# A change to a kernel

A Trainium2 kernel in raw Bass. Each change is traced through the code before it is run; then its result is given, and at the end why.

## The inputs

From the reference program:

~~~python
kernel_name = 'mk_flamingo_gated_d2_seqx_r8_5d0f57'
~~~

The reference program's inputs, by name, type and shape:

~~~text
x: float32 [8, 256, 128]
ctx_1024: float32 [8, 256, 128]
g_xattn: float32 [2]
g_ffn: float32 [2]
L0_xattn_Wq: float32 [128, 128]
L0_xattn_Wk: float32 [128, 128]
L0_xattn_Wv: float32 [128, 128]
L0_ffn_wqkv: float32 [2, 128, 1536]
L0_ffn_q_scale: float32 [2, 64]
L0_ffn_k_scale: float32 [2, 64]
L0_ffn_wo: float32 [2, 512, 128]
L0_ffn_ln_g: float32 [2, 128]
L0_ffn_ln_b: float32 [2, 128]
L0_ffn_w1: float32 [2, 128, 682]
L0_ffn_b1: float32 [2, 682]
L0_ffn_w2: float32 [2, 341, 128]
L0_ffn_b2: float32 [2, 128]
L1_xattn_Wq: float32 [128, 128]
L1_xattn_bq: float32 [128]
L1_xattn_Wk: float32 [128, 128]
L1_xattn_bk: float32 [128]
L1_xattn_Wv: float32 [128, 128]
L1_xattn_bv: float32 [128]
L1_xattn_Wo: float32 [128, 128]
L1_xattn_bo: float32 [128]
L1_ffn_Wr: float32 [128, 32]
L1_ffn_br: float32 [32]
L1_ffn_Wg_s: float32 [128, 64]
L1_ffn_bg_s: float32 [64]
L1_ffn_Wu_s: float32 [128, 64]
L1_ffn_bu_s: float32 [64]
L1_ffn_Wd_s: float32 [64, 128]
L1_ffn_bd_s: float32 [128]
L1_ffn_Wg: float32 [32, 128, 64]
L1_ffn_bg: float32 [32, 64]
L1_ffn_Wu: float32 [32, 128, 64]
L1_ffn_bu: float32 [32, 64]
L1_ffn_Wd: float32 [32, 64, 128]
L1_ffn_bd: float32 [32, 128]
~~~

## The kernel

This version passes the check below. Parts that the changes do not touch are left out, as marked.

~~~python
from contextlib import ExitStack
import numpy as np
import concourse.bass as bass
from concourse import mybir
F32 = mybir.dt.float32
BF16 = mybir.dt.bfloat16
ALU = mybir.AluOpType
ACT = mybir.ActivationFunctionType
AX_X = mybir.AxisListType.X
B, N, D = 8, 256, 128
NB = 2
TURNS = B // NB
TPB = N // 128
T = NB * TPB
TOK = T * 128
H, DH = 16, 8
SLOT = 64
LH, LD, WIN = 8, 64, 64
LAYERS = 2
INNER = LH * LD
HID = int(D * 4 * 2 / 3)
HCH = [(c, min(128, HID - c)) for c in range(0, HID, 128)]
E, I, TOPK = 32, 64, 8
PAIRS = E // 2
VS = 9 * 9
EPS = 1e-5
NEG = -1.0e30
C_ID, C_CAUSAL, C_ONES, C_MEAN, C_ROT = 0, 128, 256, 384, 512
ROTW = TPB * 2 * 2 * LD
C_ALL = C_ROT + ROTW
K_ID, K_MQ, K_MK, K_MAX, K_SEL = 0, 128, 320, 512, 512 + H * 128
K_ALL = K_SEL + PAIRS * 128
V_BG, V_BU = 0, PAIRS
V_LG, V_LB, V_B2 = 2 * PAIRS, 2 * PAIRS + LAYERS, 2 * PAIRS + 2 * LAYERS
V_B1 = V_B2 + LAYERS
V_BO = V_B1 + LAYERS * 2 * len(HCH)
V_BDS, V_BGS, V_BUS, V_ALL = V_BO + 1, V_BO + 2, V_BO + 3, V_BO + 4
def b1_column(layer, half, chunk):
    return V_B1 + chunk * 2 * LAYERS + 2 * layer + half
def shape_constants():
# ... lines 41 to 47 left out
    half = np.arange(0, LD, 2, dtype=np.float32)
# ... lines 49 to 69 left out
        for part in range(3):
            k[part * H + h, K_MAX + h * 128:K_MAX + h * 128 + 128] = -1
    for pr in range(PAIRS):
        for part in range(3):
# ... lines 74 to 77 left out
def flamingo(nc, a, out):
    with ExitStack() as ctx:
        def sb(name, shape, dt=F32):
            return ctx.enter_context(nc.sbuf_tensor(name, shape, dt))
        SET = 3
        turn_sems = []
        def sem(name):
            s = ctx.enter_context(nc.semaphore(name))
            turn_sems.append(s)
            return s
        bank = [ctx.enter_context(nc.psum_tensor(f"bank{i}", [128, 512], F32)) for i in range(8)]
        proj = (3, 4, 5, 6, 7, 2)
        ffb = ((5, 4, 3), (6, 7, 2))
        turn = (3, 4, 5, 6, 7, 5, 6, 4)
        ring, UNITS = ((0, 1, 6, 7), (0, 1, 7)), TPB * H // 2
        mring = (0, 1, 4, 5)
        def cols(b):
            return slice(N * b, N * b + N)
        def bbank(i):
            return bank[i][:, :].bitcast(BF16)
        cf = sb("cf", [128, C_ALL])
        cb = sb("cb", [128, K_ALL], BF16)
        ident, causal = cf[:, C_ID:C_ID + 128], cf[:, C_CAUSAL:C_CAUSAL + 128]
        ones, mean = cf[:, C_ONES:C_ONES + 128], cf[:, C_MEAN:C_MEAN + 128]
        identb = cb[:, K_ID:K_ID + 128]
# ... lines 103 to 109 left out
        w_2 = sb("w_2", [128, LAYERS, len(HCH), D])
# ... lines 111 to 117 left out
        vcol = sb("vcol", [128, V_ALL])
# ... lines 119 to 134 left out
        PT = sb("PT", [128, 4, 2, N])
# ... lines 136 to 138 left out
        order = nc.dram_tensor("order_dram", (NB, H, N, DH), F32, kind="Internal").ap()
# ... lines 140 to 157 left out
        arena = sb("arena", [128, 3 * 8 * INNER])
        arena2 = sb("arena2", [128, 4 * TOK])
        def part(at, cols, tile=arena):
            return tile[:, at:at + cols]
        def square(m):
            return qk_sq[:, m % 2, :] if m < 2 * T - 2 else (ln_c, ln_sq)[m % 2][:, :]
        w_raw = part(0, 384).rearrange("p (k n) -> p k n", k=3)
        vrow = arena[0:V_ALL, 512:640]
        stack = part(0, 2048).bitcast(BF16).rearrange("p (t h s) -> p t h s", t=T, h=H)
        kS = part(2048, 2048).bitcast(BF16).rearrange("p (a n) -> p a n", a=H // 2)
        part_f = part(4096, TOK)
        part_h, part_m, part_l = (part(4608 + 256 * n, 256).bitcast(BF16) for n in range(3))
        va = part(5376, 2 * T * 8 * VS).rearrange("p (t g x) -> p t g x", t=T, g=2)
        va_one = part(5376, 2 * T * 8 * VS).rearrange("p (t x) -> p t x", x=VS)[:, :, DH:DH + 1]
        qk, qk_c, qk_s = (part(4096 * n, 4096).rearrange("p (m h d) -> p m h d", m=2 * T, h=LH) for n in range(3))
        o_tok = part(8192, 2048).rearrange("p (t h d) -> p t h d", t=T, h=LH)
        oT = part(10240, 2048).rearrange("p (c n) -> p c n", c=4)
        gel, hid = (part(1536 * n, 1536).rearrange("p (c n) -> p c n", c=len(HCH)) for n in range(2))
        lkT = part(0, 2048, arena2).rearrange("p (c n) -> p c n", c=4)
        OUTER = H * DH * DH
        kf_min, kf_exp = part(10560, TOK), part(11072, TOK)
        kf, vc = kv_c[:, 0], kv_c[:, 1]
        outer = part(8192, T * OUTER).rearrange("p (t n) -> p t n", t=T)
        prod = part(4096, 2 * OUTER).rearrange("p (r n) -> p r n", r=2)
        qf, qf_min, qf_exp = (part(512 * n, TOK, arena2) for n in range(3))
        den, rden, nv, nvT, yC = ln_sq, ln_r, att, ln_c, ln_sq
        sg, up, hm = (part(1024 * n, 1024).rearrange("p (r n) -> p r n", r=2) for n in range(3))
# ... lines 185 to 195 left out
        for c, (c0, w) in enumerate(HCH):
# ... lines 197 to 261 left out
        s_pB = sem("s_pB")
        s_cB = sem("s_cB")
# ... lines 264 to 275 left out
        NSB = NB * (LH // 4 + LH // 2)
# ... lines 277 to 290 left out
        s_f1 = sem("s_f1")
        s_f2 = sem("s_f2")
        s_f3 = sem("s_f3")
        s_f4 = sem("s_f4")
# ... lines 295 to 299 left out
        s_ov = sem("s_ov")
        s_cs = sem("s_cs")
# ... lines 302 to 305 left out
        s_pr = sem("s_pr")
# ... lines 307 to 338 left out
        def flat(t):
            return t.rearrange("p t d -> p (t d)")
# ... lines 341 to 346 left out
            def load(turn):
                for src, dst in ((a["x"], x_tok), (a["ctx_1024"], c_tok)):
                    sp.dma_start(dst[:, :, :], src.rearrange("(i b) (t p) d -> i p (b t) d", b=NB, p=128)[turn])\
                      .then_inc(s_load, 16)
# ... lines 351 to 384 left out
        def _(pool):
# ... lines 386 to 390 left out
            with pool.Fori(0, TURNS) as it:
# ... lines 392 to 400 left out
                for l in range(LAYERS):
                    for m in range(2 * T):
# ... lines 403 to 410 left out
                        if m >= 2 * TPB:
# ... lines 412 to 414 left out
                            nc.gpsimd.tensor_tensor(square(m), raw, raw, ALU.mult).then_inc(s_s3, 1)
                pool.wait_ge(s_yB, NB * LAYERS)
                pool.wait_ge(s_kf, 1)
                for t in range(T):
                    nc.gpsimd.tensor_tensor(
                        outer[:, t, :].rearrange("p (h a d) -> p h a d", h=H, a=DH),
                        kf[:, t, :].rearrange("p (h a) -> p h a", h=H).unsqueeze(3).to_broadcast([128, H, DH, DH]),
                        vc[:, t, :].rearrange("p (h d) -> p h d", h=H).unsqueeze(2).to_broadcast([128, H, DH, DH]),
                        ALU.mult).then_inc(s_ov, 1)
                pool.wait_ge(s_xo, 1)
                pool.drain().then_inc(s_endG, 1)
        @block.tensor
        def _(pe):
# ... lines 428 to 430 left out
            for n in range(3):
                tr(bank[0][:, 128 * n:128 * n + 128], w_raw[:, n, :], ident)
            pe.wait_ge(s_biasW, 16 * len(bias_loads))
            tr(bank[1][:, 0:V_ALL], vrow[:, :], ident[0:V_ALL, 0:V_ALL]).then_inc(s_setT, 1)
            pe.wait_ge(s_set, SET)
            with pe.Fori(0, TURNS) as it:
                pe.wait_ge(s_go, it + 1)
                pe.sem_inc(s_seenP, 1)
                def mean_pe(src, b, to, ready, count):
                    pe.wait_ge(ready, count)
                    mm(bank[to][:, cols(b)], mean, src[:, cols(b)], start=True, stop=True).then_inc(s_mu, 1)
                def var_pe(stage, b, to):
                    pe.wait_ge(s_sq, NB * stage + b + 1)
                    mm(bank[to][:, cols(b)], mean, ln_sq[:, cols(b)], start=True, stop=True).then_inc(s_var, 1)
                def max_transposed(n, tiles, to):
                    pe.wait_ge(s_mp, 4 * n + 4)
                    for t in tiles:
                        last = tr(bbank(to)[0:3 * H, 128 * t:128 * t + 128],
                                  mx_p[:, t, :, :].rearrange("p a h -> p (a h)"), identb)
                    last.then_inc(s_mT, 1)
                    pe.wait_ge(s_mS, n + 1)
# ... lines 452 to 458 left out
                def context(n, w):
                    for t in range(T):
                        o = bank[2 + n][:, 128 * t:128 * t + 128]
                        last = mm(o, cT[:, 128 * t:128 * t + 128], w, start=True, stop=n < 2)
                        if n >= 2:
                            last = mm(o, ones[0:1, :], row[0:1, 128 * (n - 1):128 * n], start=False, stop=True)
                    last.then_inc(s_pj, 1)
# ... lines 466 to 472 left out
                def stack_transposed(n):
                    for t in range(T):
                        pe.wait_ge(s_st, 1 if n == 0 else 2 + t // TPB)
                        if n == 0 and t == 1:
                            pe.wait_ge(s_pe, 3)
                        if n == 1:
                            pe.wait_ge((s_stD, s_stK)[t % 2], t // 2 + 1)
                        for p in range(H // 2):
                            last = tr(bbank(2 + t)[:, 128 * p:128 * p + 128],
                                      stack[:, t, 2 * p:2 * p + 2, :].rearrange("p h s -> p (h s)"), identb)
                        last.then_inc(s_stT, 1)
# ... lines 484 to 491 left out
                def scores_A(n, to, before):
                    t, p = n // (H // 2), n % (H // 2)
                    pe.wait_ge(s_stA, t + 1)
                    if before > 0:
                        pe.wait_ge(s_mA, before)
                    for e in range(2):
                        last = mm(bank[to][:, 256 * e:256 * e + 256],
                                  qS[:, e, p, 128 * t:128 * t + 128],
                                  kS[:, p, N * (t // TPB):N * (t // TPB) + N], start=True, stop=True)
                    last.then_inc(s_sA, 1)
# ... lines 502 to 506 left out
                def score_A(n):
                    bb, p, kt = n // H, n % H // 2, n % 2
                    if n >= 3:
                        pe.wait_ge(s_eA, n - 2)
                    o = bank[3 + n % 3]
                    k0 = N * bb + 128 * kt
                    for e in range(2):
                        h = 2 * p + e
                        mm(o[:, N * e:N * e + N], cb[0:3 * H, K_MAX + 128 * h:K_MAX + 128 * h + 128],
                           mxT[:, N * bb:N * bb + N], start=(e == 0), stop=False, skip_group_check=True)
                    mm(o[:, :], kS[:, p, k0:k0 + 128], qS[:, :, p, N * bb:N * bb + N], start=False, stop=True,
                       skip_group_check=True).then_inc(s_zA, 1)
                def value_A(n):
                    bb, p, kt = n // H, n % H // 2, n % 2
                    pe.wait_ge(s_eA, n + 1)
                    g = p // 4
                    for e in range(2):
                        h8 = (2 * p + e) % 8
                        last = mm(bank[6 + bb][0:72, N * g:N * g + N],
                                  va[:, TPB * bb + kt, g, 72 * h8:72 * h8 + 72],
                                  PT[:, n % 4, e, 0:N], start=(p % 4 == 0 and kt == 0 and e == 0),
                                  stop=(p % 4 == 3 and kt == 1 and e == 1))
                    last.then_inc(s_oA, 1)
                def back_A(bb):
                    pe.wait_ge(s_rA, bb + 1)
                    for t in range(TPB):
                        for g in range(2):
                            last = tr(bank[1 + bb][:, 72 * (2 * t + g):72 * (2 * t + g) + 72],
                                      oraw[0:72, bb, N * g + 128 * t:N * g + 128 * t + 128], ident[0:72, 0:72])
                    last.then_inc(s_tA, 1)
                def result_A(bb):
                    pe.wait_ge((s_rdA0, s_rdA1)[bb], 16)
                    for t in range(TPB * bb, TPB * bb + TPB):
                        last = tr(bank[bb][:, 128 * t:128 * t + 128], x_tok[:, t, :], ident)
                    last.then_inc(s_yA, 1)
                LAG = 2
# ... lines 543 to 558 left out
                back_A(1)
                pe.wait_ge(s_localW, 16 * len(local_loads))
                def project(l, t):
                    pe.wait_ge(s_hh, 2 * NB * l + t // TPB + 1)
                    for part in range(3):
                        n = 3 * t + part
                        if l == 0 and n == 5:
                            pe.wait_ge(s_nA, NB)
                        if n >= 6:
                            pe.wait_ge(s_cB, l * 3 * T + n - 5)
                        mm(bank[proj[n % 6]][:, :], hT[:, :, :].rearrange("p b n -> p (b n)")[:, 128 * t:128 * t + 128],
                           w_qkv[:, l, INNER * part:INNER * part + INNER], start=True, stop=True).then_inc(s_pB, 1)
                hflat = hT[:, :, :].rearrange("p b n -> p (b n)")
                for l in range(LAYERS):
                    for t in range(T - 1):
                        if l == 0 and t == TPB:
                            result_A(1)
                            mean_pe(xT, 1, 1, s_src, NB + 2)
                            var_pe(1, 1, 1)
                        project(l, t)
                    def turned(m):
                        pe.wait_ge(s_rn, l * 2 * T + m + 1)
                        if m < 3:
                            pe.wait_ge(s_cB, l * 3 * T + m + 7)
                        for p in range(4):
                            last = tr(bank[turn[m]][:, 128 * p:128 * p + 128],
                                      qk_c[:, m, 2 * p:2 * p + 2, :].rearrange("p h d -> p (h d)"), ident)
                        last.then_inc(s_tB, 1)
# ... lines 587 to 619 left out
                    def value_B(g):
                        bb, p = g // (LH // 2), g % (LH // 2)
                        pe.wait_ge(s_eB, l * NB * LH + 2 * g + 2)
                        if g >= 2:
                            pe.wait_ge(s_rB, l * NB * LH // 2 + g - 1)
                        P = [PT[:, (2 * g + kt) % 4, :, :].rearrange("p a b -> p (a b)") for kt in range(2)]
                        for e in range(2):
                            o, h = bank[g % 2][0:LD + 1, N * e:N * e + N], 2 * p + e
                            mm(o[:, 0:192], lv[:, TPB * bb, h, :], P[0][:, 192 * e:192 * e + 192], start=True, stop=True)
                            last = mm(o[:, 128:256], lv[:, TPB * bb + 1, h, :], P[1][:, 128 * e:128 * e + 128],
                                      start=False, stop=True, skip_group_check=True)
                        last.then_inc(s_oB, 1)
                    def back_B(g):
                        base = l * NB * LH // 2
                        pe.wait_ge(s_rB, base + g + 1)
                        if g >= 2:
                            pe.wait_ge(s_nB, base + g - 1)
                        for t in range(TPB):
                            for e in range(2):
                                k = 2 * t + e
                                last = tr(bank[2 + g % 2][:, (LD + 1) * k:(LD + 1) * k + LD + 1],
                                          oraw[0:LD + 1, g % 2, N * e + 128 * t:N * e + 128 * t + 128],
                                          ident[0:LD + 1, 0:LD + 1])
                        last.then_inc(s_vB, 1)
                    def o_turned(t):
                        pe.wait_ge(s_nB, l * groups + (t // TPB + 1) * LH // 2)
                        for p in range(4):
                            last = tr(bank[6 + t % 2][:, 128 * p:128 * p + 128],
                                      o_tok[:, t, 2 * p:2 * p + 2, :].rearrange("p h d -> p (h d)"), ident)
                        last.then_inc(s_wB, 1)
                    def output(b):
                        pe.wait_ge(s_xB, l * T + TPB * (b + 1))
                        for c in range(4):
                            last = mm(bank[4 - 2 * b][:, cols(b)], w_o[:, l, c, :], oT[:, c, cols(b)], start=(c == 0), stop=(c == 3))
                        last.then_inc(s_yB, 1)
# ... lines 655 to 681 left out
                            if bb == 1 and g == g0 + 3:
                                var_pe(2 + l, 0, 4)
                    def hidden(b, c):
                        c0, w = HCH[c]
                        for half in range(2):
                            at = half * HID + c0
                            last = mm(bank[ffb[b][c]][0:w, N * half:N * half + N], w_1[:, l, at:at + w], nT[:, cols(b)],
                                      start=True, stop=True)
                        last.then_inc(s_f1, 1)
                    pe.wait_ge(s_af, NB * l + 1)
                    hidden(0, 0)
                    o_turned(2)
                    o_turned(3)
                    hidden(0, 1)
                    output(1)
                    hidden(0, 2)
                    mean_pe(hflat, 1, 1, s_hh, 2 * NB * l + NB + 2)
                    var_pe(2 + l, 1, 1)
                    pe.wait_ge(s_af, NB * l + 2)
                    for c in range(len(HCH)):
                        hidden(1, c)
                    for b in range(NB):
                        for c, (c0, w) in enumerate(HCH):
                            pe.wait_ge(s_f3, (NB * l + b) * len(HCH) + c + 1)
                            last = mm(bank[b][:, cols(b)], w_2[0:w, l, c, :], hid[0:w, c, cols(b)],
                                      start=(c == 0), stop=(c == len(HCH) - 1))
                        last.then_inc(s_f4, 1)
                def running(t):
                    pe.wait_ge(s_ov, t + 1)
                    if t >= 3:
                        pe.wait_ge(s_pr, 2 * (t - 2))
                    for half in range(2):
                        o = bank[2 + 2 * (t % 3) + half][:, :]
                        at = slice(512 * half, 512 * half + 512)
                        last = mm(o, causal, outer[:, t, at], start=True, stop=t % TPB == 0)
                        if t % TPB:
                            last = mm(o, ones, outer[:, t - 1, at], start=False, stop=True)
                        last.then_inc(s_cs, 1)
                running(0)
                for b in range(NB):
                    mean_pe(xT, b, b, s_src, 2 * NB + b + 1)
                running(1)
                for b in range(NB):
                    var_pe(4, b, b)
                running(2)
                for t in range(T):
                    pe.wait_ge(s_norm, 4 * NB + t // TPB + 1)
                    o = bank[0][:, 128 * t:128 * t + 128]
# ... lines 730 to 749 left out
                for b in range(NB):
                    var_pe(5, b, 4 + b)
                pe.wait_ge(s_expertW, 16 * len(expert_loads))
                for t in range(T):
                    pe.wait_ge(s_norm, 5 * NB + t // TPB + 1)
# ... lines 755 to 771 left out
                def weights(n):
                    mm(bank[4 + 3 * (n % 2)][:, :], cb[0:3 * E, K_SEL + 128 * n:K_SEL + 128 * n + 128],
                       wS[:, :], start=True, stop=True).then_inc(s_rp, 1)
                def down(n):
                    pe.wait_ge(s_hm, n + 1)
                    if n < PAIRS:
                        mm(bank[0][:, :], w_d[:, n, :], hm[:, n % 2, :], start=False, stop=False).then_inc(s_dn, 1)
                    else:
                        mm(bank[0][:, :], w_ds[:, :], hm[0:I, n % 2, :], start=False, stop=True).then_inc(s_dn, 1)
                gate_up(0)
                gate_up(1)
# ... lines 783 to 809 left out
        def _(act):
            A = nc.scalar.activation
            act.wait_ge(s_zero, 1)
            for dst, src in bias_loads:
                act.dma_start(dst, src).then_inc(s_biasW, 16)
            act.wait_ge(s_biasW, 16 * len(bias_loads))
            A(tg[:, :], gate[:, :], ACT.Tanh).then_inc(s_tanh, 1)
            act.wait_ge(s_set, SET)
            with act.Fori(0, TURNS) as it:
                act.wait_ge(s_go, it + 1)
                act.sem_inc(s_seenA, 1)
                def log_exp():
                    act.preload_act_table_set("natural_log_exp_and_others")
                def norm_act(stage, b, frm):
                    n = NB * stage + b + 1
                    act.wait_ge(s_var, n)
                    A(ln_r[:, cols(b)], bank[frm][:, cols(b)], ACT.Ln, bias=EPS).then_inc(s_lg, 1)
                    act.wait_ge(s_lg, n)
                    A(ln_r[:, cols(b)], ln_r[:, cols(b)], ACT.Exp, scale=-0.5).then_inc(s_rstd, 1)
                def max_act(n, at, frm):
                    act.wait_ge(s_mT, n + 1)
                    A(mxT[:, at], bbank(frm)[0:3 * H, at], ACT.Copy).then_inc(s_mS, 1)
                act.wait_ge(s_inT, 2)
                A(cT[:, :], bank[1][:, :], ACT.Copy).then_inc(s_cT, 1)
# ... lines 834 to 856 left out
                for n in range(NB * H):
# ... lines 858 to 862 left out
                    A(PT[:, n % 4, :, 0:N], bank[3 + n % 3][:, :].rearrange("p (e q) -> p e q", e=2), ACT.Exp,
                      scale=float(DH) ** -0.5).then_inc(s_eA, 1)
                    if n == 3:
                        act.wait_ge(s_km, 1)
# ... lines 867 to 873 left out
                for l in range(LAYERS):
                    def inverse(t):
                        act.wait_ge(s_sm, l * T + t + 1)
                        A(qk_lg[:, 2 * t:2 * t + 2, :], qk_ss[:, 2 * t:2 * t + 2, :], ACT.Ln, scale=2.0 ** 20)\
                            .then_inc(s_sl, 1)
                        act.wait_ge(s_sl, l * T + t + 1)
                        A(qk_in[:, 2 * t:2 * t + 2, :], qk_lg[:, 2 * t:2 * t + 2, :], ACT.Exp, scale=-0.5,
                          bias=float(10 * np.log(2.0))).then_inc(s_si, 1)
                    def projected(t):
                        for part in range(3):
# ... lines 884 to 899 left out
                    def out_of_psum(m):
                        act.wait_ge(s_tB, l * 2 * T + m + 1)
                        t, src = m // 2, bank[turn[m]]
                        v = src[:, :].rearrange("p (a n) -> p a n", a=4)
                        if m % 2:
                            A(lkT[:, :, 128 * t:128 * t + 128], v, ACT.Copy).then_inc(s_uB, 1)
                        else:
                            for e in range(2):
                                last = A(lqT[64 * e:64 * e + 64, e, :, 128 * t:128 * t + 128],
                                         v[64 * e:64 * e + 64], ACT.Copy)
                            last.then_inc(s_uB, 1)
                    base = l * NB * LH
                    def raw_B(g):
                        act.wait_ge(s_oB, base // 2 + g + 1)
                        if g >= 2:
                            act.wait_ge(s_vB, base // 2 + g - 1)
                        A(oraw[0:LD + 1, g % 2, :], bank[g % 2][0:LD + 1, :], ACT.Copy).then_inc(s_rB, 1)
                    def turned_out(t):
                        act.wait_ge(s_wB, l * T + t + 1)
                        A(oT[:, :, 128 * t:128 * t + 128], bank[6 + t % 2][:, :].rearrange("p (a n) -> p a n", a=4),
                          ACT.Copy).then_inc(s_xB, 1)
# ... lines 921 to 942 left out
                            A(PT[:, n % 4, :, :].rearrange("p a b -> p (a b)")[:, 0:2 * w], bank[5 + n % 3][:, 0:2 * w],
                              ACT.Exp, scale=8.0).then_inc(s_eB, 1)
                            if n >= n0 + 3 and n % 2:
                                raw_B((n - 3) // 2)
                            if bb == 0 and n in (1, 5):
                                inverse(TPB + n // 4)
                        if bb == 1:
                            norm_act(2 + l, 0, 4)
                        raw_B((n0 + LH) // 2 - 1)
                    turned_out(2)
                    turned_out(3)
                    norm_act(2 + l, 1, 1)
                    for b in range(NB):
                        for c, (c0, w) in enumerate(HCH):
                            v = b1_column(l, 1, c)
                            act.wait_ge(s_f1, (NB * l + b) * len(HCH) + c + 1)
                            A(gel[0:w, c, cols(b)], bank[ffb[b][c]][0:w, N:2 * N], ACT.Gelu, bias=vcol[0:w, v:v + 1])\
                                .then_inc(s_f2, 1)
                    log_exp()
                for b in range(NB):
                    norm_act(4, b, b)
                act.wait_ge(s_fm, 1)
                A(qf_exp[:, :], qf_min[:, :], ACT.Exp).then_inc(s_fe, 1)
                act.wait_ge(s_de, 1)
                A(rden[:, :], den[:, :], ACT.Ln, bias=1e-6).then_inc(s_dl, 1)
                act.wait_ge(s_dl, 1)
                A(rden[:, :], rden[:, :], ACT.Exp, scale=-1.0).then_inc(s_dr, 1)
# ... lines 970 to 994 left out
        def _(dve):
            V = nc.vector
# ... lines 997 to 1002 left out
            V.tensor_copy(flat(w_a), bank[0][:, 0:384])
            V.tensor_copy(vcol[:, :], bank[1][:, 0:V_ALL]).then_inc(s_set, 1)
            dve.wait_ge(s_const, 32)
            dve.wait_ge(s_biasW, 16 * len(bias_loads))
            h2 = LD // 2
            for l in range(LAYERS):
# ... lines 1009 to 1014 left out
            dve.wait_ge(s_tanh, 1)
            V.tensor_tensor(bog[:, :], vcol[:, V_BO:V_BO + 1], tg[:, 1:2], ALU.mult).then_inc(s_set, 1)
            dve.wait_ge(s_set, SET)
            with dve.Fori(0, TURNS) as it:
                dve.wait_ge(s_go, it + 1)
                dve.sem_inc(s_seenD, 1)
                def centred(stage, b, src, frm):
                    dve.wait_ge(s_mu, NB * stage + b + 1)
                    V.tensor_tensor(ln_c[:, cols(b)], src[:, cols(b)], bank[frm][:, cols(b)], ALU.subtract).then_inc(s_cen, 1)
                    dve.wait_ge(s_cen, NB * stage + b + 1)
                    V.tensor_tensor(ln_sq[:, cols(b)], ln_c[:, cols(b)], ln_c[:, cols(b)], ALU.mult).then_inc(s_sq, 1)
                def normal(stage, b, dst):
                    dve.wait_ge(s_rstd, NB * stage + b + 1)
                    V.tensor_tensor(dst[:, cols(b)], ln_c[:, cols(b)], ln_r[:, cols(b)], ALU.mult).then_inc(s_norm, 1)
                def split(n, src, hi, mid, lo, res, s, k0):
                    V.tensor_copy(hi, src).then_inc(s, 1)
                    dve.wait_ge(s, k0 + 1)
                    V.tensor_tensor(res, src, hi, ALU.subtract).then_inc(s, 1)
                    dve.wait_ge(s, k0 + 2)
                    V.tensor_copy(mid, res).then_inc(s, 1)
                    dve.wait_ge(s, k0 + 3)
                    V.tensor_tensor(lo, res, mid, ALU.subtract).then_inc(s, 1)
                    dve.wait_ge(s, k0 + 4)
                def split_stack(n, step, src, at, tiles):
                    split(0, src, part_h[:, at], part_m[:, at], part_l[:, at], part_f[:, at], s_sp, 4 * step)
                    st = stack[:, tiles, :, 0:48].rearrange("p t h (s d) -> p (t h) s d", d=DH)
                    parts = [p[:, at].rearrange("p (h d) -> p h d", d=DH) for p in (part_h, part_m, part_l)]
                    if n == 0:
                        order = (0, 1, 2, 0, 1, 0)
                    else:
                        dve.wait_ge(s_stT, T)
                        order = (0, 0, 0, 1, 1, 2)
                    for slot, part in enumerate(order):
                        last = V.tensor_copy(st[:, :, slot, :], parts[part])
                    last.then_inc(s_st, 1)
                def scaled(m, l):
                    dve.wait_ge(s_si, l * T + m // 2 + 1)
                    dve.wait_ge(s_ra, l * 2 * T + m + 1)
                    V.tensor_tensor(qk_c[:, m], qk_c[:, m], qk_in[:, m, :].unsqueeze(2).to_broadcast([128, LH, LD]),
                                    ALU.mult).then_inc(s_rn, 1)
                def max_split(n, ts):
                    split(n, mx[:, ts, :], mx_p[:, ts, 0, :], mx_p[:, ts, 1, :], mx_p[:, ts, 2, :], mx_r[:, ts, :],
                          s_mp, 4 * n)
# ... lines 1058 to 1073 left out
                def maxima_A(bb):
                    for n in range(UNITS * bb, UNITS * bb + UNITS):
                        t, p = n // (H // 2), n % (H // 2)
                        to = ring[bb][(n - UNITS * bb) % len(ring[bb])]
                        dve.wait_ge(s_sA, n + 1)
                        V.tensor_reduce(mx[:, t, 2 * p:2 * p + 2], bank[to][:, :].rearrange("p (e k) -> p e k", e=2),
                                        AX_X, ALU.max).then_inc(s_mA, 1)
                    dve.wait_ge(s_mA, UNITS * (bb + 1))
                    max_split(bb, slice(TPB * bb, TPB * bb + TPB))
# ... lines 1083 to 1085 left out
                V.scalar_tensor_tensor(out=flat(kf), in0=flat(kf), scalar=0.0, in1=kf_exp[:, :],
                                       op0=ALU.max, op1=ALU.add).then_inc(s_kf, 1)
                def quotient_A(bb):
                    dve.wait_ge(s_tA, bb + 1)
                    src = bank[1 + bb][:, 0:TPB * 144].rearrange("p (a x) -> p a x", x=9)
                    r = rsum[:, TPB * bb:TPB * bb + TPB, :].rearrange("p t h -> p (t h)").unsqueeze(2)
                    V.reciprocal(r, src[:, :, 8:9]).then_inc(s_qA, 1)
                    dve.wait_ge(s_qA, bb + 1)
                    V.tensor_tensor(att[:, TPB * bb:TPB * bb + TPB, :].rearrange("p t (h d) -> p (t h) d", d=DH),
                                    src[:, :, 0:8], r.to_broadcast([128, TPB * H, DH]), ALU.mult).then_inc(s_nA, 1)
                def shifted(b):
                    V.tensor_copy(hT[0:64, b, :], fT[0:64, cols(b)])
                    V.tensor_copy(hT[64:128, b, 1:N], fT[64:128, N * b:N * b + N - 1]).then_inc(s_hh, 1)
                def stream_A(bb):
                    dve.wait_ge(s_yA, bb + 1)
                    V.scalar_tensor_tensor(out=xT[:, cols(bb)], in0=bank[bb][:, cols(bb)], scalar=tg[:, 0:1],
                                           in1=xT[:, cols(bb)], op0=ALU.mult, op1=ALU.add).then_inc(s_src, 1)
                def normal_A(bb):
                    normal(1, bb, fT)
                    dve.wait_ge(s_norm, NB + bb + 1)
                    shifted(bb)
# ... lines 1107 to 1112 left out
                for l in range(LAYERS):
                    b2 = l * 2 * T
                    def rotated(m):
# ... lines 1116 to 1120 left out
                        V.tensor_reduce(qk_ss[:, m, :], square(m).rearrange("p (h d) -> p h d", h=LH),
                                        AX_X, ALU.add).then_inc(s_ss, 1)
                        if m % 2:
                            dve.wait_ge(s_ss, b2 + m + 1)
                            V.tensor_scalar(qk_ss[:, m - 1:m + 1, :], qk_ss[:, m - 1:m + 1, :], 1e-24, None, ALU.max)\
                             .then_inc(s_sm, 1)
                        tab = rot[:, l, t % TPB, m % 2, 0, :].unsqueeze(1).to_broadcast([128, LH, LD])
                        V.tensor_tensor(qk_c[:, m], qk[:, m], tab, ALU.mult).then_inc(s_rc, 1)
                        dve.wait_ge(s_rc, b2 + m + 1)
                        dve.wait_ge(s_rs, b2 + m + 1)
                        V.tensor_tensor(qk_c[:, m], qk_c[:, m], qk_s[:, m], ALU.add).then_inc(s_ra, 1)
                    def maxima(bb):
                        n = NSB // NB * bb
                        for t, per in ((0, 4), (1, 2)):
                            w = 128 + WIN * t
                            for h0 in range(0, LH, per):
                                dve.wait_ge(s_sB, l * NSB + n + 1)
                                V.tensor_reduce(mx[:, TPB * bb + t, h0:h0 + per],
                                                bank[mring[n % 4]][:, 0:w * per].rearrange("p (h k) -> p h k", h=per),
                                                AX_X, ALU.max).then_inc(s_mB, 1)
                                n += 1
                        dve.wait_ge(s_mB, l * NSB + n)
                        max_split(NB + NB * l + bb, slice(TPB * bb, TPB * bb + TPB))
                    def quotient_B(g):
                        k = l * NB * LH // 2 + g
                        bb, p = g // (LH // 2), g % (LH // 2)
                        dve.wait_ge(s_vB, k + 1)
                        src = bank[2 + g % 2][:, 0:4 * (LD + 1)].rearrange("p (t e x) -> p t e x", t=TPB, e=2)
                        r = rsum[:, TPB * bb:TPB * bb + TPB, 2 * p:2 * p + 2]
                        V.reciprocal(r.unsqueeze(3), src[:, :, :, LD:LD + 1]).then_inc(s_qB, 1)
                        dve.wait_ge(s_qB, k + 1)
                        V.tensor_tensor(o_tok[:, TPB * bb:TPB * bb + TPB, 2 * p:2 * p + 2, :], src[:, :, :, 0:LD],
                                        r.unsqueeze(3).to_broadcast([128, TPB, 2, LD]), ALU.mult).then_inc(s_nB, 1)
                    rotated(0)
                    rotated(1)
# ... lines 1156 to 1180 left out
                    maxima(1)
                    def normal_B(b):
                        normal(2 + l, b, nT)
                        dve.wait_ge(s_norm, NB * (2 + l) + b + 1)
                        V.tensor_scalar(nT[:, cols(b)], nT[:, cols(b)], vcol[:, V_LG + l:V_LG + l + 1],
                                        vcol[:, V_LB + l:V_LB + l + 1], ALU.mult, ALU.add).then_inc(s_af, 1)
                    def output_added(b):
                        dve.wait_ge(s_yB, NB * l + b + 1)
                        V.tensor_tensor(fT[:, cols(b)], fT[:, cols(b)], bank[4 - 2 * b][:, cols(b)], ALU.add).then_inc(s_zz, 1)
                        dve.wait_ge(s_zz, NB * l + b + 1)
                        shifted(b)
                    output_added(0)
                    quotient_B(4)
                    centred(2 + l, 0, hflat, 4)
                    quotient_B(5)
                    quotient_B(6)
                    normal_B(0)
                    quotient_B(7)
                    output_added(1)
                    centred(2 + l, 1, hflat, 1)
                    normal_B(1)
                    for b in range(NB):
                        for c, (c0, w) in enumerate(HCH):
                            dve.wait_ge(s_f2, (NB * l + b) * len(HCH) + c + 1)
                            v = b1_column(l, 0, c)
                            V.scalar_tensor_tensor(out=hid[0:w, c, cols(b)], in0=bank[ffb[b][c]][0:w, 0:N],
                                                   scalar=vcol[0:w, v:v + 1], in1=gel[0:w, c, cols(b)],
                                                   op0=ALU.add, op1=ALU.mult).then_inc(s_f3, 1)
                    for b in range(NB):
                        dve.wait_ge(s_f4, NB * l + b + 1)
                        V.scalar_tensor_tensor(out=fT[:, cols(b)], in0=bank[b][:, cols(b)],
                                               scalar=vcol[:, V_B2 + l:V_B2 + l + 1], in1=fT[:, cols(b)],
                                               op0=ALU.add, op1=ALU.add).then_inc(s_f5, 1)
                        dve.wait_ge(s_f5, NB * l + b + 1)
                        if l + 1 < LAYERS:
                            shifted(b)
                        else:
                            V.scalar_tensor_tensor(out=xT[:, cols(b)], in0=fT[:, cols(b)], scalar=tg[:, 2:3],
                                                   in1=xT[:, cols(b)], op0=ALU.mult, op1=ALU.add).then_inc(s_src, 1)
                for b in range(NB):
                    centred(4, b, xT, b)
                for b in range(NB):
                    normal(4, b, nT)
                dve.wait_ge(s_cq, 1)
                V.tensor_scalar(qf_min[:, :], bank[0][:, :], 0.0, None, ALU.min).then_inc(s_fm, 1)
                dve.wait_ge(s_fe, 1)
                V.scalar_tensor_tensor(out=qf[:, :], in0=bank[0][:, :], scalar=0.0, in1=qf_exp[:, :],
                                       op0=ALU.max, op1=ALU.add).then_inc(s_ff, 1)
                dve.wait_ge(s_ff, 1)
                def times_q(t):
                    for half in range(2):
                        dve.wait_ge(s_cs, 2 * t + half + 1)
                        q = qf[:, 128 * t + 64 * half:128 * t + 64 * half + 64].rearrange("p (h d) -> p h d", d=DH)
                        V.tensor_tensor(prod[:, t % 2, 512 * half:512 * half + 512].rearrange("p (h a d) -> p h a d", a=DH, d=DH),
                                        bank[2 + 2 * (t % 3) + half][:, :].rearrange("p (h a d) -> p h a d", a=DH, d=DH),
                                        q.unsqueeze(2).to_broadcast([128, H // 2, DH, DH]), ALU.mult).then_inc(s_pr, 1)
                def quotient(t):
                    dve.wait_ge(s_pr, 2 * t + 2)
                    V.tensor_reduce(nv[:, t, :], prod[:, t % 2, :].rearrange("p (a d) -> p a d", d=DH), AX_X, ALU.add)\
                     .then_inc(s_rd, 1)
                    dve.wait_ge(s_rd, t + 1)
                    if t == 0:
                        dve.wait_ge(s_nr, 2)
                    V.scalar_tensor_tensor(out=nv[:, t, :], in0=nv[:, t, :], scalar=-1.0,
                                           in1=rden[:, 128 * t:128 * t + 128], op0=ALU.mult, op1=ALU.mult)\
                     .then_inc(s_nn, 1)
                times_q(0)
                dve.wait_ge(s_zs, 1)
                V.tensor_tensor(den[:, :], qf[:, :], bank[1][:, :], ALU.mult).then_inc(s_de, 1)
                def stream_C(b):
                    dve.wait_ge(s_yc, b + 1)
                    V.tensor_scalar(yC[:, cols(b)], bank[1 + 6 * b][:, cols(b)], tg[:, 1:2], bog[:, :], ALU.mult, ALU.add)\
                     .then_inc(s_yd, 1)
                    dve.wait_ge(s_yd, b + 1)
                    V.tensor_tensor(xT[:, cols(b)], yC[:, cols(b)], xT[:, cols(b)], ALU.add).then_inc(s_src, 1)
                times_q(1)
                dve.wait_ge(s_dr, 1)
                V.scalar_tensor_tensor(out=den[:, :], in0=den[:, :], scalar=1e-6, in1=rden[:, :],
                                       op0=ALU.add, op1=ALU.mult).then_inc(s_nr, 1)
                dve.wait_ge(s_nr, 1)
                V.scalar_tensor_tensor(out=rden[:, :], in0=den[:, :], scalar=-2.0, in1=rden[:, :],
                                       op0=ALU.add, op1=ALU.mult).then_inc(s_nr, 1)
                quotient(0)
                times_q(2)
# ... lines 1265 to 1274 left out
                dve.wait_ge(s_le, 1)
                V.tensor_scalar(flat(r_1), flat(r_e), 1.0, None, ALU.add).then_inc(s_la, 1)
                dve.wait_ge(s_la, 1)
                V.reciprocal(flat(aff), flat(r_1)).then_inc(s_la, 1)
# ... lines 1279 to 1281 left out
                for t in range(T):
                    dve.wait_ge(s_tk, t + 1)
                    V.match_replace(rep[:, t, :], top[:, t, :], aff[:, t, :], -1.0).then_inc(s_tk, 1)
                V.tensor_reduce(tsum[:, :], top[:, :, :], AX_X, ALU.add).then_inc(s_tw, 1)
                dve.wait_ge(s_tw, 1)
                V.tensor_scalar(tsum[:, :], tsum[:, :], 1e-9, None, ALU.add).then_inc(s_tw, 1)
                dve.wait_ge(s_tw, 2)
                V.reciprocal(tinv[:, :], tsum[:, :]).then_inc(s_tw, 1)
                dve.wait_ge(s_tk, 2 * T)
                V.scalar_tensor_tensor(out=flat(w_m), in0=flat(rep), scalar=-1.0, in1=flat(aff),
                                       op0=ALU.is_equal, op1=ALU.mult).then_inc(s_tw, 1)
                dve.wait_ge(s_tw, 4)
                V.tensor_tensor(w_t[:, :, :], w_m[:, :, :], tinv[:, :].unsqueeze(2).to_broadcast([128, T, E]), ALU.mult)\
# ... lines 1295 to 1319 left out
                dve.wait_ge(s_y1, 1)
                V.tensor_tensor(xT[:, :], yD[:, :], xT[:, :], ALU.add).then_inc(s_x4, 1)
                dve.wait_ge(s_xo, 1)
                dve.drain().then_inc(s_endD, 1)
_OUT = ((B, N, D), "float32")
def kernel(**inputs):
# ... lines 1326 to 1333 left out
    for name, v in list(inputs.items()) + [("c_f32", c_f32), ("c_bf16", c_bf16.astype(_ml.bfloat16))]:
        v = _np.ascontiguousarray(v)
        arrays[f"in_{name}"] = v
        args[name] = nc.dram_tensor(f"in_{name}", v.shape, _mybir.dt.from_np(v.dtype), kind="ExternalInput").ap()
    shape, dtype = _OUT
    out = nc.dram_tensor("out_0", shape, _mybir.dt.from_np(_np.dtype(dtype)), kind="ExternalOutput").ap()
# ... lines 1340 to 1343 left out
~~~

## The check

Each version is built for the chip and then run in the instruction-level simulator with its race detector on. The run must end, and the outputs must be finite and agree with the reference within bounds. A version can fail by a data race, a semaphore race, a deadlock, NaN or inf, wrong values, a read of memory that it has not written, or a refusal by the build. The simulator fills memory that was never written with NaN and refuses most reads of bytes that still belong to an earlier tile.

## Change 1, to the kernel above

~~~diff
--- before.py
+++ after.py
@@ -90,6 +90,7 @@
         ffb = ((5, 4, 3), (6, 7, 2))
         turn = (3, 4, 5, 6, 7, 5, 6, 4)
         ring, UNITS = ((0, 1, 6, 7), (0, 1, 7)), TPB * H // 2
+        run = (4, 6, 2)
         mring = (0, 1, 4, 5)
         def cols(b):
             return slice(N * b, N * b + N)
@@ -568,9 +569,20 @@
                             pe.wait_ge(s_cB, l * 3 * T + n - 5)
                         mm(bank[proj[n % 6]][:, :], hT[:, :, :].rearrange("p b n -> p (b n)")[:, 128 * t:128 * t + 128],
                            w_qkv[:, l, INNER * part:INNER * part + INNER], start=True, stop=True).then_inc(s_pB, 1)
+                def running(t):
+                    pe.wait_ge(s_ov, t + 1)
+                    if t >= 3:
+                        pe.wait_ge(s_pr, 2 * (t - 2))
+                    for half in range(2):
+                        o = bank[run[t % 3] + half][:, :]
+                        at = slice(512 * half, 512 * half + 512)
+                        last = mm(o, causal, outer[:, t, at], start=True, stop=t % TPB == 0)
+                        if t % TPB:
+                            last = mm(o, ones, outer[:, t - 1, at], start=False, stop=True)
+                        last.then_inc(s_cs, 1)
                 hflat = hT[:, :, :].rearrange("p b n -> p (b n)")
                 for l in range(LAYERS):
-                    for t in range(T - 1):
+                    for t in range(0 if l == 0 else 1, T - 1):
                         if l == 0 and t == TPB:
                             result_A(1)
                             mean_pe(xT, 1, 1, s_src, NB + 2)
@@ -688,6 +700,12 @@
                             last = mm(bank[ffb[b][c]][0:w, N * half:N * half + N], w_1[:, l, at:at + w], nT[:, cols(b)],
                                       start=True, stop=True)
                         last.then_inc(s_f1, 1)
+                    def contracted(b):
+                        for c, (c0, w) in enumerate(HCH):
+                            pe.wait_ge(s_f3, (NB * l + b) * len(HCH) + c + 1)
+                            last = mm(bank[b][:, cols(b)], w_2[0:w, l, c, :], hid[0:w, c, cols(b)],
+                                      start=(c == 0), stop=(c == len(HCH) - 1))
+                        last.then_inc(s_f4, 1)
                     pe.wait_ge(s_af, NB * l + 1)
                     hidden(0, 0)
                     o_turned(2)
@@ -697,27 +715,15 @@
                     hidden(0, 2)
                     mean_pe(hflat, 1, 1, s_hh, 2 * NB * l + NB + 2)
                     var_pe(2 + l, 1, 1)
+                    contracted(0)
                     pe.wait_ge(s_af, NB * l + 2)
                     for c in range(len(HCH)):
                         hidden(1, c)
-                    for b in range(NB):
-                        for c, (c0, w) in enumerate(HCH):
-                            pe.wait_ge(s_f3, (NB * l + b) * len(HCH) + c + 1)
-                            last = mm(bank[b][:, cols(b)], w_2[0:w, l, c, :], hid[0:w, c, cols(b)],
-                                      start=(c == 0), stop=(c == len(HCH) - 1))
-                        last.then_inc(s_f4, 1)
-                def running(t):
-                    pe.wait_ge(s_ov, t + 1)
-                    if t >= 3:
-                        pe.wait_ge(s_pr, 2 * (t - 2))
-                    for half in range(2):
-                        o = bank[2 + 2 * (t % 3) + half][:, :]
-                        at = slice(512 * half, 512 * half + 512)
-                        last = mm(o, causal, outer[:, t, at], start=True, stop=t % TPB == 0)
-                        if t % TPB:
-                            last = mm(o, ones, outer[:, t - 1, at], start=False, stop=True)
-                        last.then_inc(s_cs, 1)
-                running(0)
+                    if l + 1 < LAYERS:
+                        project(l + 1, 0)
+                    else:
+                        running(0)
+                    contracted(1)
                 for b in range(NB):
                     mean_pe(xT, b, b, s_src, 2 * NB + b + 1)
                 running(1)
@@ -949,15 +955,21 @@
                         if bb == 1:
                             norm_act(2 + l, 0, 4)
                         raw_B((n0 + LH) // 2 - 1)
+                    def gelu(b, c):
+                        w = HCH[c][1]
+                        v = b1_column(l, 1, c)
+                        act.wait_ge(s_f1, (NB * l + b) * len(HCH) + c + 1)
+                        A(gel[0:w, c, cols(b)], bank[ffb[b][c]][0:w, N:2 * N], ACT.Gelu, bias=vcol[0:w, v:v + 1])\
+                            .then_inc(s_f2, 1)
+                    gelu(0, 0)
                     turned_out(2)
                     turned_out(3)
+                    gelu(0, 1)
+                    gelu(0, 2)
+                    log_exp()
                     norm_act(2 + l, 1, 1)
-                    for b in range(NB):
-                        for c, (c0, w) in enumerate(HCH):
-                            v = b1_column(l, 1, c)
-                            act.wait_ge(s_f1, (NB * l + b) * len(HCH) + c + 1)
-                            A(gel[0:w, c, cols(b)], bank[ffb[b][c]][0:w, N:2 * N], ACT.Gelu, bias=vcol[0:w, v:v + 1])\
-                                .then_inc(s_f2, 1)
+                    for c in range(len(HCH)):
+                        gelu(1, c)
                     log_exp()
                 for b in range(NB):
                     norm_act(4, b, b)
@@ -1196,17 +1208,14 @@
                     quotient_B(6)
                     normal_B(0)
                     quotient_B(7)
-                    output_added(1)
-                    centred(2 + l, 1, hflat, 1)
-                    normal_B(1)
-                    for b in range(NB):
-                        for c, (c0, w) in enumerate(HCH):
-                            dve.wait_ge(s_f2, (NB * l + b) * len(HCH) + c + 1)
-                            v = b1_column(l, 0, c)
-                            V.scalar_tensor_tensor(out=hid[0:w, c, cols(b)], in0=bank[ffb[b][c]][0:w, 0:N],
-                                                   scalar=vcol[0:w, v:v + 1], in1=gel[0:w, c, cols(b)],
-                                                   op0=ALU.add, op1=ALU.mult).then_inc(s_f3, 1)
-                    for b in range(NB):
+                    def times_gelu(b, c):
+                        w = HCH[c][1]
+                        v = b1_column(l, 0, c)
+                        dve.wait_ge(s_f2, (NB * l + b) * len(HCH) + c + 1)
+                        V.scalar_tensor_tensor(out=hid[0:w, c, cols(b)], in0=bank[ffb[b][c]][0:w, 0:N],
+                                               scalar=vcol[0:w, v:v + 1], in1=gel[0:w, c, cols(b)],
+                                               op0=ALU.add, op1=ALU.mult).then_inc(s_f3, 1)
+                    def layer_added(b):
                         dve.wait_ge(s_f4, NB * l + b + 1)
                         V.scalar_tensor_tensor(out=fT[:, cols(b)], in0=bank[b][:, cols(b)],
                                                scalar=vcol[:, V_B2 + l:V_B2 + l + 1], in1=fT[:, cols(b)],
@@ -1217,6 +1226,16 @@
                         else:
                             V.scalar_tensor_tensor(out=xT[:, cols(b)], in0=fT[:, cols(b)], scalar=tg[:, 2:3],
                                                    in1=xT[:, cols(b)], op0=ALU.mult, op1=ALU.add).then_inc(s_src, 1)
+                    times_gelu(0, 0)
+                    output_added(1)
+                    times_gelu(0, 1)
+                    centred(2 + l, 1, hflat, 1)
+                    times_gelu(0, 2)
+                    normal_B(1)
+                    layer_added(0)
+                    for c in range(len(HCH)):
+                        times_gelu(1, c)
+                    layer_added(1)
                 for b in range(NB):
                     centred(4, b, xT, b)
                 for b in range(NB):
@@ -1232,7 +1251,7 @@
                         dve.wait_ge(s_cs, 2 * t + half + 1)
                         q = qf[:, 128 * t + 64 * half:128 * t + 64 * half + 64].rearrange("p (h d) -> p h d", d=DH)
                         V.tensor_tensor(prod[:, t % 2, 512 * half:512 * half + 512].rearrange("p (h a d) -> p h a d", a=DH, d=DH),
-                                        bank[2 + 2 * (t % 3) + half][:, :].rearrange("p (h a d) -> p h a d", a=DH, d=DH),
+                                        bank[run[t % 3] + half][:, :].rearrange("p (h a d) -> p h a d", a=DH, d=DH),
                                         q.unsqueeze(2).to_broadcast([128, H // 2, DH, DH]), ALU.mult).then_inc(s_pr, 1)
                 def quotient(t):
                     dve.wait_ge(s_pr, 2 * t + 2)
~~~

### Trace

1. Hunks in order.
   - `run = (4, 6, 2)` is new.
   - `running` moves up and takes bank `run[t % 3] + half`.
   - The project loop starts at t=1 when l is 1.
   - `contracted(b)` wraps the w_2 product: banks 0/1, `s_f3`, `s_f4`.
   - On PE, `contracted(0)` now precedes `hidden(1,·)`. Then come `project(1,0)` (l=0) or `running(0)` (l=1), then `contracted(1)`.
   - On ACT, `gelu(0,·)` is spread around `turned_out`, with an added `log_exp()`.
   - On DVE, `times_gelu(0,·)` is interleaved with `output_added(1)`, `centred` and `normal_B(1)`. `layer_added(0)` precedes `times_gelu(1,·)`.
   - `times_q` reads the new banks.

2. Sizes. HID = int(341.33) = 341, so HCH has widths 128, 128, 85. T=4, TOK=512, N=256. `gel` is arena columns 0:1536 and `hid` is 1536:3072, 512 columns per chunk. `qk` is `part(0, 4096)`, eight slices of 512. So qk[0] is gel chunk 0, qk[1] is gel chunk 1, qk[2] is gel chunk 2, and qk[3] to qk[5] are hid.

3. Can the new order deadlock at l=0?
   - PE: hidden(0,0), o_turned(2), o_turned(3), hidden(0,1), output(1), hidden(0,2), mean, var, contracted(0).
   - ACT: gelu(0,0) needs `s_f1` 1; turned_out(2) and (3) need `s_wB`; gelu(0,1) and (0,2) need `s_f1` 2 and 3; norm_act needs `s_var`.
   - DVE: times_gelu(0,0) needs `s_f2` 1; output_added(1) needs `s_yB` 2, after turned_out; centred needs `s_mu`, whose mean needs `s_hh` 4, given by output_added(1).
   - contracted(0) needs `s_f3` 3, from times_gelu(0,2), which needs only gelu(0,2) and the centred before it. normal_B(1) then gives `s_af` 2.

   Every wait has an earlier supplier, and no cycle appears.

4. Does `project(1, 0)` have a reachable wait? It waits for `s_hh` at 2·2·1+0+1 = 5. Increments: two from normal_A, two from output_added, the fifth from `layer_added(0)` through `shifted(0)`. That needs `s_f4` 1 from contracted(0), issued earlier on PE. It is reachable, and hT batch 0 is written before the read. The l=1 loop then starts at t=1, so `s_pB` keeps its order and count: 12 from layer 0, then 13, 14, 15.

5. PSUM of the early project: n = 0, 1, 2 gives banks 3, 4, 5, with no `s_cB` wait since n < 6. Last readers there are gelu(0,·) and times_gelu(0,·) on ffb[0] = (5,4,3), plus the batch 0 layer norm in bank 4. DVE issues layer_added(0) after those, and its `s_f4` wait and `s_hh` increment follow `s_f3` and `s_f2`. While project runs, times_gelu(1,·) reads banks 6, 7, 2, so no bank is shared. Project at t=1 uses 6, 7, 2 after contracted(1) has waited for every `s_f3`.

6. contracted(0) writes bank 0, last read by raw_B(6). ACT issued that before gelu(0,·), which feeds `s_f2` and `s_f3`. contracted(1) writes bank 1 columns 256:512, last read by centred and norm_act for batch 1; normal_B(1) precedes `s_af`, which hidden(1,·) waits for. layer_added(0) reads bank 0 only. Banks close.

7. Does gelu(0,0), now ahead of turned_out, overwrite live arena data? It writes columns 0:256 of chunk 0, inside qk[0]. It waits for `s_f1`, hence `s_af` from DVE, long after rotated(0) read qk[0]. times_gelu(0,0) writes hid, inside qk[3]; DVE has passed that too. o_tok (8192) and oT (10240) lie elsewhere. The extra `log_exp()` precedes norm_act's Ln and Exp; by the Trainium skill on ScalarE a table-set switch costs time.

8. Now the arena under the hoisted project. Before the change, `project(1,0)` followed both contractions on PE, and those had waited for all `s_f3`. The skill on TensorE says matmuls start and complete in program order, so `s_pB` 13 proved that every times_gelu had finished reading `gel`. That implied order is removed with the move. Does `s_pB` 13 still prove it? The new chain behind it holds `s_hh` 5, which comes from layer_added(0), and DVE issues that before:
   `for c in range(len(HCH)): times_gelu(1, c)`.
   So `s_pB` 13 to 15 say nothing of times_gelu(1,0) or (1,1).

9. Who writes qk? `rotated` on DVE reads `qk[:, m]`, and `project` waits on `s_cB` before reusing a bank, so PSUM is copied out by ACT's `projected(t)`, whose body is partly left out. For t=0 this concerns m=0 and 1, arena 0:1024. ACT reaches it after gelu(1,2) and log_exp, with `s_pB` as the natural condition. Meanwhile DVE reads `gel[0:w, c, cols(1)]`: columns 256:512 for c=0 and 768:1024 for c=1. These are bytes of qk[0] and qk[1]. ACT and DVE are separate engines, and no printed wait orders the ACT write after `s_f3` 4 and 5. Gelu(1,c) signals DVE through `s_f2`, but nothing returns to ACT.

10. Does the same reach further? hid for batch 1 is read by contracted(1), and qk[2] upward is written for t ≥ 1, after project(1,1). That stands behind contracted(1) on PE, so those slices are safe. Only qk[0] and qk[1] are exposed. In layer 1 the hoisted work is running(0), with no arena write.

11. running(0) at l=1: `s_ov` 1 needs `s_yB` 4 on Pool, so output(1) has finished with oT before `outer` overwrites it. Banks 4, 5 were read by times_gelu(0,·), ahead of normal_B(1) and the `s_af` 4 that hidden(1,·) awaited. running(1) uses 6, 7 after `s_src` 6, past times_gelu(1,·). running(2) uses 2, 3, likewise free. running(3) uses 4, 5 behind `s_pr` 2. Both sides use `run`, so the producer and `times_q` agree.

12. var_pe(5,·) uses banks 4 and 5, which now hold running(3) instead of running(1). The order of times_q(3) against stream_C(0) is in the left-out lines, so that point stays open.

13. Weighing: waits and bank reuse close where printed. The early project removes the only printed order between times_gelu(1,0), (1,1) reading gel and layer 1's projected(0) writing the same arena columns. The unseen part of `projected` could hold a wait, but the former order made none necessary. The forecast is a data race in SBUF between ACT and DVE, met in the first turn at the start of layer 1.

Verdict before the run: it fails with a data race (chance of passing: 24 in 100).

### Result

The version failed with a data race.

~~~text
RaceCondition: Single-core race (core 0)
WRITE(arena) without proper synchronization with prior op READ(arena) which is DVE instruction #222, but this WRITE is only synchronized with DVE instructions through #221.
Prior Instruction I-2742 : DVE TensorScalarPtr wait:S[s_f2]>=4 out=[dt.float32@arena_set+1792:[[12288, 128], [1, 256]]] in=[dt.float32@bank6_set:[[512, 128], [1, 256]], dt.float32@vcol_set+38:[[54, 128], [1, 1]], dt.float32@arena_set+256:[[12288, 128], [1, 256]]] op0=AluOpType.add reverse0=False op1=AluOpType.mult reverse1=False apply_transpose=False is_tensor_scalar_addr=False is_scalar_tensor_tensor=True is_tensor_tensor_scan=False negate_second_output=False  update:S[s_f3]++1
Current Instruction I-2066 : ACT Activation wait:S[s_pB]>=13 out=[dt.float32@arena_set:[[12288, 128], [1, 512]]] in=[dt.float32@bank3_set:[[512, 128], [1, 512]], 0, 1, 0] func=ActivationFunctionType.Copy  update:S[s_cB]++1
~~~

## Trying a fix

Steps 8 and 9 found it: I-2742 is `times_gelu(1, 0)` (`s_f2` 4) reading `gel` at `arena_set+256`; I-2066 is ACT's layer 1 copy (`s_pB` 13) over 0:512. ACT must wait until `s_f3` counts all six reads, covering `qk[1]`; a PE wait would undo the hoist.

~~~diff
--- before.py
+++ after.py
@@ -972,4 +972,6 @@
                         gelu(1, c)
                     log_exp()
+                    if l + 1 < LAYERS:
+                        act.wait_ge(s_f3, NB * (l + 1) * len(HCH))
                 for b in range(NB):
                     norm_act(4, b, b)
~~~

Count 6 follows every layer 0 `times_gelu`, so the copies into `qk[0]` and `qk[1]` come after the reads. DVE needs only `gelu(1, 2)` and earlier ACT work to reach it, so no cycle appears; increment 7 needs ACT's later Gelu, so the count cannot race. The remaining risk is the rotated `run` banks against left-out lines, notably `running(3)` and `var_pe(5, ·)` on banks 4 and 5. A pass is likely. Chance of passing: 84 in 100.

The patched version passed the check.

The run, in the simulator and not on a chip, confirms that the named pair is now ordered. The patch cures the fault and keeps the hoist. "must wait until `s_f3` counts all six reads" is too strong: five cover `gel` chunks 0 and 1, and `qk[2]` lies behind `contracted(1)`. The sixth count also holds ACT behind `times_gelu(1, 2)`; a count of five rests on step 10's reading of the partly omitted `projected` and was not run. No run tested the new banks alone.

## Why change 1 failed

The rule is from the code and the message, with the statement of the Trainium skill (The Big Picture) that engines synchronise only through semaphores: a count covers only work ordered before its increment. Before the change, both contractions stood ahead of the projection on PE and waited for every `s_f3`. A chip is exposed too, though ACT's remaining gelus and table load may hide it (not run).

The trace in hindsight. Step 8 decided it, with step 9 naming the columns. Step 9 rested on the partly omitted `projected`; the message supplies the write. It names only the `times_gelu(1, 0)` pair; the second overlap in step 9, 768:1024 with `times_gelu(1, 1)`, is likely by the same order but is not reported. Step 12 left open banks 4 and 5 under `running(3)` and `var_pe(5,·)`. The patched version keeps `run` unchanged and passed, so the check found no fault there; the left-out lines still hide the order.

To carry over. When a producer is hoisted ahead of other work on its queue, list what its completion semaphore used to imply, and check the bytes that its consumer reads or writes for conflicting accesses that neither it nor another wait still covers.
